# A change to a kernel

A Trainium2 kernel in raw Bass. Each change is traced through the code before it is run; then its result is given, and at the end why.

## The inputs

The reference program's inputs, by name, type and shape:

~~~text
L0_attn_x: float32 [2, 1024, 128]
L0_attn_in_proj_w: float32 [512, 128]
L0_attn_conv_w: float32 [256, 1, 4]
L0_attn_conv_b: float32 [256]
L0_attn_x_proj_w: float32 [96, 256]
L0_attn_dt_proj_w: float32 [256, 64]
L0_attn_dt_proj_b: float32 [256]
L0_attn_A_log: float32 [256, 16]
L0_attn_Dp: float32 [256]
L0_attn_out_proj_w: float32 [128, 256]
L0_ffn_weight: float32 [128, 128]
L0_ffn_bias: float32 [128]
L1_attn_A_log: float32 [16]
L1_attn_B: float32 [16, 128]
L1_attn_C: float32 [128, 16]
L1_attn_D: float32 [128]
L1_attn_W_delta: float32 [128, 128]
L1_attn_b_delta: float32 [128]
L1_ffn_Wr: float32 [128, 8]
L1_ffn_norm_w: float32 [8, 128]
L1_ffn_Wg: float32 [8, 128, 256]
L1_ffn_Wu: float32 [8, 128, 256]
L1_ffn_Wd: float32 [8, 256, 128]
L1_ffn_f_norm: float32 [128]
L1_ffn_fWg: float32 [128, 64]
L1_ffn_fWu: float32 [128, 64]
L1_ffn_fWd: float32 [64, 128]
~~~

## The kernel

This version passes the check below. Parts that the changes do not touch are left out, as marked.

~~~python
from contextlib import ExitStack
import concourse.bass as bass
from concourse import mybir
F32 = mybir.dt.float32
F32R = mybir.dt.float32r
F16 = mybir.dt.float16
BF16 = mybir.dt.bfloat16
F8 = mybir.dt.float8e4
U32 = mybir.dt.uint32
ALU = mybir.AluOpType
ACT = mybir.ActivationFunctionType
AX = mybir.AxisListType
P = 128
BATCH, LENGTH = 2, 1024
TOKENS = BATCH * LENGTH
CHUNK = 512
BLOCKS = CHUNK // P
CHUNKS = TOKENS // CHUNK
PER_BATCH = LENGTH // CHUNK
HALVES = 2
INNER = HALVES * P
STATE = 16
RANK = 64
TAPS = 4
EXPERTS = 8
HIDDEN = 256
SIDE = 64
CAPACITY = 512
LN_EPS = 1e-5
RMS_EPS = 1e-6
UNITS = HALVES * STATE
STEPS = CHUNKS * UNITS
RING = 3
DRIVES = 6
PRODUCTS = 7
NONE = frozenset()
FOURTH = frozenset(range(1, UNITS, 4))
THIRD = frozenset(range(2, UNITS, 3))
ODD = frozenset(range(1, UNITS, 2))
PAIRED = (NONE, NONE, NONE, NONE)
QUARTER = frozenset(range(3, UNITS, 4))
MULTIPLIED = (QUARTER, QUARTER, THIRD, ODD)
ROWS = 4
GROUP = 2
NETS = EXPERTS + 1
EXP_LN = "natural_log_exp_and_others"
GELU = "gelu_and_others"
SILU = "silu_and_others"
PARAMS = {
# ... lines 50 to 59 left out
PARAM_COLS = _n
FIRST_COLS = AT["out_proj"][0]
STEP = tuple(k / HALVES for k in range(UNITS))
PLACES = {
# ... lines 64 to 77 left out
    "tensor": {
# ... lines 79 to 93 left out
        "finish 3": (-11.3131, -10.6667, -10.1818, -9.5354, -7.9192, -7.596, -6.9495, -6.7879, -6.1414, -5.9798, -5.8182, -5.6566, -5.4949, -5.3333, -5.1717, -5.0101, -4.6869, -4.3636, -4.202, -4.0404, -3.7172, -3.3939, -3.2323, -2.9091, -2.5859, -2.4242, -2.101, -1.9394, -1.1313, -0.9697, -0.6465, -0.4848),
        "tail 2": (6.9495, 7.1111, 8.8889, 9.5354, 9.697, 11.1515, 11.4747, 12.1212, 12.4444, 12.9293, 13.2525, 13.7374, 14.2222, 14.3838, 16, 16.1616),
        "gate 2": (14.5455, 14.7071, 15.6768, 16.4848, 16.9697, 17.6162, 18.101, 19.0707, 19.2323, 19.7172, 20.3636, 20.6869, 21.6566, 21.8182, 22.6263, 22.7879, 23.7576),
        "up 2": (15.1919, 15.8384, 16.3232, 17.1313, 17.4545, 18.2626, 18.7475, 19.3939, 19.8788, 20.202, 21.1717, 21.3333, 22.1414, 22.303, 23.1111, 23.2727, 23.596),
        "tail 3": (0.6465, 0.8081, 1.9394, 2.4242, 2.5859, 3.5556, 4.0404, 4.8485, 5.4949, 6.4646, 6.9495, 8.0808, 8.404, 8.5657, 9.8586, 10.0202),
        "down 2": (17.2929, 17.7778, 18.9091, 20.5253, 21.0101, 21.9798, 23.4343, 23.9192, 24.2424),
        "gate 3": (8.7273, 8.8889, 9.0505, 9.2121, 10.6667, 10.8283, 10.9899, 11.1515, 12.1212, 12.4444, 12.6061, 13.5758, 13.7374, 13.899, 15.0303, 15.1919, 15.3535),
        "up 3": (9.3737, 9.5354, 9.697, 10.1818, 10.3434, 10.5051, 11.3131, 11.798, 11.9596, 12.2828, 13.0909, 13.2525, 14.0606, 14.3838, 14.5455, 14.7071, 15.5152),
        "down 3": (11.4747, 11.6364, 12.7677, 12.9293, 13.4141, 14.2222, 14.8687, 15.6768, 15.8384),
    },
    "scalar": {
        "pre 0": (0, 1.0127, 1.2152, 1.6203, 2.0253, 2.6329, 2.8354, 3.038, 3.2405),
        "split": (0.2025, 0.4051, 0.6076, 0.8101, 1.4177, 1.8228, 2.2278, 2.4304),
        "step 0": (3.443, 3.6456, 3.8481, 5.0633, 5.2658, 5.6709, 5.8734, 6.481, 6.6835, 7.0886, 7.2911, 7.4937, 7.6962, 7.8987, 8.1013, 8.3038, 8.5063, 8.7089, 8.9114, 9.1139, 9.3165, 9.9241, 10.1266, 10.3291, 10.5316, 10.7342, 10.9367, 11.1392, 11.3418, 11.5443, 11.7468, 11.9494),
        "pre 1": (-11.9494, -11.7468, -11.5443, -11.3418, -11.1392, -10.5316, -9.9241, -9.7215, -9.1139),
# ... lines 109 to 152 left out
    "vector": {
# ... lines 154 to 177 left out
        "fin 1": (31.2982, 31.8596),
        "gated 3": (0.1404, 5.7544),
        "join 2": (21.4737, 21.8947, 22.3158, 22.5965, 23.1579, 23.4386, 23.7193, 24.2807, 24.4211, 24.5614, 25.1228, 25.2632, 25.6842, 25.8246, 26.1053, 26.386, 26.9474),
        "tail 3": (6.1754, 6.4561, 6.7368, 6.8772, 7.5789, 7.8596, 8, 8.8421, 9.4035, 9.9649, 10.2456, 10.6667, 11.0877, 11.3684, 11.6491, 12.4912),
        "accum 2": (23.0175, 23.2982, 24.1404, 24.7018, 24.9825, 25.5439, 26.5263, 26.807, 27.2281),
        "fin 2": (27.5088, 27.7895),
        "join 3": (11.9298, 12.0702, 12.2105, 12.3509, 12.6316, 12.7719, 13.0526, 13.193, 13.4737, 13.614, 14.0351, 14.3158, 14.4561, 14.7368, 15.0175, 15.1579, 15.2982),
        "accum 3": (12.9123, 13.3333, 13.7544, 13.8947, 14.1754, 14.5965, 14.8772, 15.4386, 15.5789),
        "fin 3": (15.7193, 15.8596),
    },
}
class Marks:
    def __init__(self, sem, names):
        self.sem, self.names = sem, names.split()
        assert len(set(self.names)) == len(self.names)
    def done(self, c, name):
        return c * len(self.names) + self.names.index(name) + 1
def build(nc, x_t, params, w_gate, w_up, w_down, bc_dram, out):
    with ExitStack() as ctx:
        def sb(name, shape, dt=F32):
            return ctx.enter_context(nc.sbuf_tensor(name, shape, dt))
        def bank(name):
            return ctx.enter_context(nc.psum_tensor(name, [P, 512], F32))
        def sem(name):
            return ctx.enter_context(nc.semaphore(name))
        par = sb("par", [P, PARAM_COLS])
        def par_of(name):
            a, w = AT[name]
            return par[:, a:a + w]
# ... lines 207 to 215 left out
        w_in = {k: [sb(f"{k}{part}", [P, EXPERTS, HIDDEN], F32R) for part in range(2)] for k in ("wg", "wu")}
        wd = sb("wd", [P, EXPERTS, 2, P])
# ... lines 218 to 226 left out
        before = sb("before", [P, P], BF16)
# ... lines 228 to 232 left out
        hidden = sb("hidden", [P, 2, 2, CHUNK])
        sp_relu = sb("sp_relu", [P, HALVES, CHUNK])
        acc = sb("acc", [P, BLOCKS, P])
        result = acc
# ... lines 237 to 258 left out
        rstd = sb("rstd", [P, BLOCKS])
# ... lines 260 to 277 left out
        hn_parts = [sb(f"hn_part{part}", [P, CHUNK], F32R) for part in range(2)]
# ... lines 279 to 294 left out
        late = sb("late", [P, BLOCKS, EXPERTS])
        kept = sb("kept", [P, BLOCKS])
        weight0 = sb("weight0", [P, BLOCKS, EXPERTS])
        net_weight = sb("net_weight", [P, BLOCKS, NETS])
# ... lines 299 to 301 left out
        stats4 = sb("stats4", [P, BLOCKS, 6])
        moments4 = sb("moments4", [P, BLOCKS, 2])
        var_log4 = sb("var_log4", [P, BLOCKS])
        rstd4 = sb("rstd4", [P, BLOCKS])
        shift4 = sb("shift4", [P, BLOCKS])
        ps_y = bank("ps_y")
        ps_state = [bank(f"ps_state{i}") for i in range(RING)]
        ps_tail = bank("ps_tail")
        ps_net = [bank("ps_net0"), bank("ps_net1")]
        ps_acc = bank("ps_acc")
        LAST = CHUNKS - 1
        def pre_bank(c, k):
            return (*ps_net, ps_tail, ps_acc, *ps_state)[k] if c == 0 else ps_net[k % 2]
        def banks_of(c):
            return [*ps_net, *ps_state] if c == LAST else ps_net
        def net_place(e, kind, f):
            return 4 * e + 2 * (kind == "wu") + f if e < EXPERTS else 4 * e + (kind == "wu")
        def net_bank(c, e, kind, f):
            banks = banks_of(c)
            return banks[net_place(e, kind, f) % len(banks)]
        def out_bank(c, e):
            return ps_y if c == LAST and e % 2 else ps_acc
        loaded_first = sem("loaded_first")
        loaded_x = [sem(f"loaded_x{c}") for c in range(CHUNKS)]
        loaded_rest = sem("loaded_rest")
        loaded_gate = sem("loaded_gate")
        loaded_up = sem("loaded_up")
        loaded_down = sem("loaded_down")
        stored = sem("stored")
# ... lines 331 to 360 left out
        tail_dve = Marks(sem("tail_dve"), "st1 mo1 sh1 r2 st2 mo2 sh2 rest drive scan keep st3 mo3 sh3 vr msq inv "
                         "lo lg top cen tot tinv probs sort where wf p1 p2 picked late over kept w0 w wsum xw red psum pbef")
        tail_pool = Marks(sem("tail_pool"), "bias")
        l1_pool = Marks(sem("l1_pool"), "b sp")
        l1_dve = Marks(sem("l1_dve"), "b sp")
        gate_pe = sem("gate_pe")
        gelu_act = sem("gelu_act")
        up_pe = sem("up_pe")
        hidden_dve = sem("hidden_dve")
        down_pe = sem("down_pe")
        acc_dve = sem("acc_dve")
        fin_act = Marks(sem("fin_act"), "l rstd result")
        fin_dve = Marks(sem("fin_dve"), "st mo sh")
        def after(eng, marks, c, name):
            eng.wait_ge(marks.sem, marks.done(c, name))
        def delta_made(eng, c, h):
            if c == 0:
                after(eng, first_dve, 0, f"delta{h}")
            else:
                after(eng, delta_pool, c - 1, f"delta{h}")
        def l1_made(eng, c):
            if c == LAST:
                after(eng, l1_dve, 0, "sp")
            else:
                after(eng, l1_pool, c, "sp")
        def tokens(c):
            return c // PER_BATCH, c % PER_BATCH * CHUNK
        def block_of(ap, j):
            return ap[:, j * P:(j + 1) * P]
        def multiplied(g):
            return g % UNITS in MULTIPLIED[g // UNITS]
        def absorbed(g):
            return g % UNITS + 1 in PAIRED[g // UNITS]
        def count(which, g):
            return sum(map(which, range(g + 1)))
        def by_pool(g):
            return multiplied(g)
        def by_vector(g):
            return not multiplied(g)
        def summed(g):
            return not absorbed(g)
        def paired(g):
            return g % UNITS in PAIRED[g // UNITS]
        def made(eng, g):
            if multiplied(g):
                eng.wait_ge(product_pool, count(by_pool, g))
            else:
                eng.wait_ge(product_dve, count(by_vector, g))
        def added(eng, g):
            if absorbed(g):
                eng.wait_ge(pair_pool, count(paired, g + 1))
            else:
                eng.wait_ge(y_pe, count(summed, g))
        def carried(eng, g):
            which = by_pool if multiplied(g) else by_vector
            eng.wait_ge(carry_pool if multiplied(g) else carry_dve,
                        sum(which(i) for i in range(g + 1) if i // UNITS % PER_BATCH == 0))
        def blocks_of(ap):
            return ap.rearrange("p (j d) -> p j d", j=BLOCKS)
        def run(engine, **parts):
            places = PLACES[engine]
            order = sorted((STATE * c + at, c, i, k) for i, kind in enumerate(parts)
                           for c in range(1 if kind == "split" else CHUNKS)
                           for k, at in enumerate(places[f"{kind} {c}" if f"{kind} {c}" in places else kind]))
            for i in range(len(parts)):
                mine = [(c, k) for _, c, j, k in order if j == i]
                assert mine == sorted(mine)
            kinds = list(parts.values())
            for _, c, i, k in order:
                kinds[i](c, k)
        block = ctx.enter_context(nc.Block())
        @block.sync
        def _(sp):
            sp.dma_start(par[:, 0:FIRST_COLS], params[:, 0:FIRST_COLS]).then_inc(loaded_first, 16)
            for c in range(CHUNKS):
                b, t0 = tokens(c)
                sp.dma_start(x_in[:, b, TAPS - 1 + t0:TAPS - 1 + t0 + CHUNK],
                             x_t[:, c * CHUNK:(c + 1) * CHUNK]).then_inc(loaded_x[c], 16)
                if c == 0:
                    sp.dma_start(par[:, FIRST_COLS:], params[:, FIRST_COLS:]).then_inc(loaded_rest, 16)
            sp.dma_start(w_loaded["wg"], w_gate).then_inc(loaded_gate, 16)
            sp.dma_start(w_loaded["wu"], w_up).then_inc(loaded_up, 16)
            sp.dma_start(wd[:], w_down).then_inc(loaded_down, 16)
            def pair(m, ring, arrived, row, used):
                c, r = divmod(m, UNITS // 2)
                n = 2 * r % STATE
                if m >= ROWS:
                    for g in (2 * (m - ROWS), 2 * (m - ROWS) + 1):
                        used(sp, g)
                if r == 0:
                    sp.wait_ge(rows_out, 16 * (c + 1))
                sp.dma_start(ring[:, m % ROWS, :, :],
                             bc_dram[c % 2, None, row + n:row + n + 2, :].broadcast_to([P, 2, CHUNK])).then_inc(arrived[m % ROWS], 16)
            def driven(eng, g):
                eng.wait_ge(drive_pool, g + 1)
            def pre(c, k):
                if k == 4:
                    after(sp, pre_act, c, "low")
                    if c >= 2:
                        for i in range(ROWS):
                            sp.wait_ge(b_in[i], 16 * (UNITS // 2 // ROWS) * (c - 1))
                            sp.wait_ge(c_in[i], 16 * (UNITS // 2 // ROWS) * (c - 1))
                    sp.dma_start(bc_dram[c % 2], low[RANK:RANK + 2 * STATE, :]).then_inc(rows_out, 16)
            def step(c, k):
                g = c * UNITS + k
                if g == 0:
                    for m in range(ROWS - 1):
                        pair(m, b_row, b_in, 0, driven)
                        if m < ROWS - 2:
                            pair(m, c_row, c_in, STATE, made)
                if g % 2 == 0:
                    if g // 2 + ROWS - 2 < STEPS // 2:
                        pair(g // 2 + ROWS - 2, c_row, c_in, STATE, made)
                    if g // 2 + ROWS - 1 < STEPS // 2:
                        pair(g // 2 + ROWS - 1, b_row, b_in, 0, driven)
            def fin(c, k):
                after(sp, fin_act, c, "result")
                sp.dma_start(out[c * CHUNK:(c + 1) * CHUNK, :].rearrange("(j t) d -> t j d", j=BLOCKS),
                             result[:, :, :]).then_inc(stored, 16)
            run("sync", pre=pre, step=step, fin=fin)
            sp.wait_ge(stored, 16 * CHUNKS)
        @block.tensor
        def _(pe):
            mm, turn = nc.tensor.matmul, nc.tensor.transpose
            def setup():
                after(pe, setup_dve, 0, "diag")
                for h in range(HALVES):
                    for k in range(TAPS):
                        last = mm(block_of((ps_y, ps_acc)[h][:, :], k), in_x[:, h, :], conv_diag[:, h, k, :], start=True, stop=True)
                    last.then_inc(setup_pe.sem, 1)
            def pre(c, k):
# ... lines 492 to 496 left out
                if k < 2:
# ... lines 498 to 502 left out
                    if c > 2 and k == 0:
                        pe.wait_ge(gelu_act, 2 * NETS * (c - 2))
                        pe.wait_ge(hidden_dve, 2 * NETS * (c - 2))
                    pe.wait_ge(loaded_x[c], 16)
                    for tap in range(TAPS):
# ... lines 508 to 524 left out
            def finish(c, k):
                g = c * UNITS + k
                h, n = divmod(k, STATE)
                if n == 0:
# ... lines 529 to 531 left out
                    else:
                        pe.wait_ge(gated_dve, c * HALVES + h)
                    mm(ps_y[:, :], skip_diag[:, h, :], u[:, c % 2, h, :], start=True, stop=False).then_inc(skip_pe, 1)
                if absorbed(g):
                    return
                if paired(g):
                    pe.wait_ge(pair_pool, count(paired, g))
                else:
                    made(pe, g)
                mm(ps_y[:, :], ident, product[:, g % PRODUCTS, :], start=False, stop=(n == STATE - 1)).then_inc(y_pe, 1)
            def tail(c, k):
                q = c % 2
# ... lines 544 to 571 left out
                if k == 6:
                    after(pe, tail_act, c, "x2t")
                    mm(ps_tail[:, :], par_of("l1_delta"), x2_t[:, :], start=True, stop=True).then_inc(tail_pe.sem, 1)
                if k == 7:
                    after(pe, tail_act, c, "relu")
                    mm(ps_tail[0:STATE, :], par_of("l1_b"), x2_t[:, :], start=True, stop=True).then_inc(tail_pe.sem, 1)
                if k == 8:
                    after(pe, tail_act, c, "bx")
                    l1_made(pe, c)
                    mm(ps_tail[0:STATE, :], mean_w[:, :], l1_sp[:, :], start=True, stop=True).then_inc(tail_pe.sem, 1)
                if k == 9:
                    after(pe, tail_act, c, "decay")
# ... lines 584 to 608 left out
                        mm(o, before[:, :], picked[:, j, :], start=True, stop=False)
                        for i in range(j):
                            mm(o, ones[:, :], picked[:, i, :], start=False, stop=False)
                        last = mm(o, ones[:, :], picked_before[:, :], start=False, stop=True)
                    last.then_inc(tail_pe.sem, 1)
            def room(c, e, kind, f):
                place = net_place(e, kind, f) - len(banks_of(c))
                if place < 0:
                    return
                was, i = divmod(place, 4)
                m = NETS * c + was
                if i < 2:
                    pe.wait_ge(gelu_act, 2 * m + i + 1)
                else:
                    pe.wait_ge(hidden_dve, 2 * m + i - 1)
            def layer_in(c, kind, e, f):
                for i, (wp, hp) in enumerate(((0, 0), (0, 1), (1, 0))):
                    last = mm(net_bank(c, e, kind, f)[:, :], w_in[kind][wp][:, e, f * P:(f + 1) * P], hn_parts[hp][:, :],
                              start=(i == 0), stop=(i == 2))
                return last
            def gate(c, i):
                e, f = divmod(i, 2)
                if i == 0:
                    after(pe, tail_act, c, "hi")
                    after(pe, tail_dve, c, "lo")
                    if c + 2 < CHUNKS:
                        after(pe, pre_act, c + 2, "relu1")
                    if c == 0:
                        pe.wait_ge(split_dve, 2 * EXPERTS)
                        after(pe, setup_dve, 0, "side_u")
                        pe.wait_ge(loaded_down, 16)
                    if c:
                        pe.wait_ge(hidden_dve, 2 * NETS * c)
                        pe.wait_ge(gelu_act, 2 * NETS * c)
                room(c, e, "wg", f)
                if e == EXPERTS:
                    mm(net_bank(c, e, "wg", 0)[0:SIDE, :], side_g[:, :], hn_t[:, :], start=True, stop=True).then_inc(gate_pe, 2)
                else:
                    layer_in(c, "wg", e, f).then_inc(gate_pe, 1)
            def up(c, i):
                e, f = divmod(i, 2)
                if i == 0:
                    pe.wait_ge(gate_pe, 2 * NETS * c + 2)
                room(c, e, "wu", f)
                if e == EXPERTS:
                    mm(net_bank(c, e, "wu", 0)[0:SIDE, :], side_u[:, :], hn_t[:, :], start=True, stop=True).then_inc(up_pe, 2)
                else:
                    layer_in(c, "wu", e, f).then_inc(up_pe, 1)
            def down(c, e):
                m = NETS * c + e
                pe.wait_ge(hidden_dve, 2 * m + 2)
                if e == 0:
                    if c:
                        pe.wait_ge(acc_dve, NETS * c)
                elif c < LAST or e > 1:
                    pe.wait_ge(acc_dve, m - (c == LAST))
                for j in range(BLOCKS):
                    for f in range(2 if e < EXPERTS else 1):
                        if e < EXPERTS:
                            last = mm(block_of(out_bank(c, e)[:, :], j), hidden[:, m % 2, f, j * P:(j + 1) * P], wd[:, e, f, :],
                                      start=(f == 0), stop=(f == 1))
                        else:
                            last = mm(block_of(out_bank(c, e)[:, :], j), hidden[0:SIDE, m % 2, 0, j * P:(j + 1) * P],
                                      par_of("side_d")[0:SIDE, :], start=True, stop=True)
                last.then_inc(down_pe, 1)
            setup()
            run("tensor", pre=pre, finish=finish, tail=tail, gate=gate, up=up, down=down)
        @block.scalar
        def _(act):
            table = [None]
            def use(name):
                if table[0] != name:
                    nc.scalar.preload_act_table_set(name)
                    table[0] = name
            def do(marks, out_, in_, func, **kw):
                nc.scalar.activation(out_, in_, func, **kw).then_inc(marks.sem, 1)
            def copy(marks, out_, in_, **kw):
                nc.scalar.copy(out_, in_, **kw).then_inc(marks.sem, 1)
            def setup():
                use(EXP_LN)
                act.wait_ge(loaded_first, 16)
                act.wait_ge(pool_const, 3)
                do(setup_act, decay_rate[:, :, :], par_of("a_log").rearrange("p (h n) -> p h n", h=HALVES), ACT.Exp)
                act.wait_ge(loaded_rest, 16)
                do(setup_act, l1_rate[:, :], par_of("l1_a_log")[0:STATE, :], ACT.Exp)
                for h in range(HALVES):
                    after(act, setup_pe, 0, f"conv{h}")
                    copy(setup_act, conv_proj[:, h, :, :], (ps_y, ps_acc)[h][:, :].rearrange("p (k d) -> p k d", k=TAPS))
# ... lines 697 to 738 left out
            def split(c, e):
                for kind, loaded in (("wg", loaded_gate), ("wu", loaded_up)):
                    act.wait_ge(loaded, 16)
                    nc.scalar.mul(w_in[kind][0][:, e, :], w_loaded[kind][:, e, :],
                                  par_of("norm_w")[:, e:e + 1]).then_inc(split_act, 1)
            def step(c, k):
                g = c * UNITS + k
# ... lines 746 to 761 left out
            def rsqrt(marks, c, log, log_name, in_, eps_, out_):
                do(marks, log, in_, ACT.Ln, bias=eps_)
                after(act, marks, c, log_name)
                do(marks, out_, log, ACT.Exp, scale=-0.5)
            def normalise(marks, out_, of, scales, shifts):
                for j in range(BLOCKS):
                    last = nc.scalar.activation(out_[:, j, :], of(j), ACT.Identity,
                                                bias=shifts[:, j:j + 1], scale=scales[:, j:j + 1])
                last.then_inc(marks.sem, 1)
            def tail(c, k):
# ... lines 772 to 826 left out
                if k == 13:
                    after(act, tail_pe, c, "hnt")
                    if c:
                        act.wait_ge(gate_pe, 2 * NETS * c)
                        act.wait_ge(up_pe, 2 * NETS * c)
                    copy(tail_act, hn_t[:, :], ps_tail[:, :])
                    copy(tail_act, hn_parts[0][:, :], ps_tail[:, :])
# ... lines 834 to 837 left out
                if k == 16:
                    after(act, tail_dve, c, "xw")
                    if c:
                        act.wait_ge(stored, 16 * c)
                    for j in range(BLOCKS):
                        last = nc.scalar.mul(acc[:, j, :], x3[:, j, :], x_weight[:, j:j + 1])
                    last.then_inc(tail_act.sem, 1)
            def gate(c, i):
                e, f = divmod(i, 2)
                m = NETS * c + e
                rows, inc = (P, 1) if e < EXPERTS else (SIDE, 2)
                use(GELU)
                act.wait_ge(gate_pe, 2 * m + f + inc)
                if m >= GROUP:
                    act.wait_ge(hidden_dve, 2 * (m - GROUP) + 2)
                nc.scalar.activation(gelu[0:rows, m % GROUP, f, :], net_bank(c, e, "wg", f)[0:rows, :], ACT.Gelu).then_inc(gelu_act, inc)
            def fin(c, k):
                if k == 0:
                    use(EXP_LN)
                    after(act, fin_dve, c, "mo")
                    rsqrt(fin_act, c, var_log4[:, :], "l", moments4[:, :, 1], eps[:, 0:1], rstd4[:, :])
                if k == 1:
                    after(act, fin_dve, c, "sh")
                    normalise(fin_act, result, lambda j: acc[:, j, :], rstd4, shift4)
            setup()
            run("scalar", pre=pre, split=split, step=step, tail=tail, gate=gate, fin=fin)
        @block.gpsimd
        def _(pool):
# ... lines 866 to 868 left out
            def settle(c, h):
                q = c % 2
                if c == 0:
                    return
                after(pool, rest_dve, c, f"rest{h}")
                after(pool, pre_act, c, f"relu{h}")
                nc.gpsimd.tensor_tensor(delta[:, q, h, :], sp_relu[:, h, :], delta[:, q, h, :],
                                        ALU.subtract).then_inc(delta_pool.sem, 1)
                after(pool, delta_pool, c - 1, f"b{h}")
                after(pool, pre_act, c, f"ln{h}")
                nc.gpsimd.tensor_tensor(delta[:, q, h, :], delta[:, q, h, :], sp_ln[:, h, :],
                                        ALU.add).then_inc(delta_pool.sem, 1)
            def make_du(c, h):
                delta_made(pool, c, h)
                if c:
                    pool.wait_ge(drive_pool, UNITS * (c - 1) + STATE * (h + 1))
                nc.gpsimd.tensor_tensor(du[:, h, :], delta[:, c % 2, h, :], u[:, c % 2, h, :], ALU.mult).then_inc(du_pool, 1)
# ... lines 886 to 901 left out
            def tail(c, k):
                if k == 2:
                    after(pool, tail_act, c, "x1")
                    nc.gpsimd.tensor_tensor(x1_bias[:, :, :], x1[:, :, :],
                                            par_of("ffn_b")[:, None, :].broadcast_to([P, BLOCKS, P]),
                                            ALU.add).then_inc(tail_pool.sem, 1)
                if k == 7 and c < LAST:
                    after(pool, tail_dve, c, "rest")
                    after(pool, tail_act, c, "relu")
                    nc.gpsimd.tensor_tensor(l1_sp[:, :], l1_relu, l1_sp[:, :], ALU.subtract).then_inc(l1_pool.sem, 1)
                    after(pool, l1_pool, c, "b")
                    after(pool, tail_act, c, "ln")
                    nc.gpsimd.tensor_tensor(l1_sp[:, :], l1_sp[:, :], l1_ln, ALU.add).then_inc(l1_pool.sem, 1)
            def multiply(c, k):
                g = c * UNITS + k
# ... lines 917 to 928 left out
            def pair(c, k):
                g = c * UNITS + k
                if not paired(g):
                    return
                made(pool, g - 1)
                made(pool, g)
                nc.gpsimd.tensor_tensor(product[:, g % PRODUCTS, :], product[:, (g - 1) % PRODUCTS, :],
                                        product[:, g % PRODUCTS, :], ALU.add).then_inc(pair_pool, 1)
            run("gpsimd", settle=settle, du=make_du, step=step, multiply=multiply, pair=pair, tail=tail)
        @block.vector
        def _(dve):
            v = nc.vector
            def do(marks, ins):
                ins.then_inc(marks.sem, 1)
            def own(marks, c, name):
                dve.wait_ge(marks.sem, marks.done(c, name))
            def setup():
                dve.wait_ge(loaded_first, 16)
                for h in range(HALVES):
                    for k in range(TAPS):
                        i = h * TAPS + k
                        last = v.tensor_scalar(conv_diag[:, h, k, :], ident, conv_w[:, i:i + 1], None, ALU.mult)
                do(setup_dve, last)
                do(setup_dve, v.memset(x_in[:, :, 0:TAPS - 1], 0.0))
                for h in range(HALVES):
                    last = v.tensor_scalar(skip_diag[:, h, :], ident, skip[:, h:h + 1], None, ALU.mult)
                do(setup_dve, last)
                dve.wait_ge(loaded_rest, 16)
                after(dve, setup_act, 0, "l1_exp")
                v.tensor_scalar(l1_rate[:, :], l1_rate[:, :], -1.0, None, ALU.mult)
                do(setup_dve, v.tensor_scalar(decay_rate[:, :, :], decay_rate[:, :, :], -1.0, None, ALU.mult))
                do(setup_dve, v.memset(ones[:, :], 1.0))
                w = par_of("ffn_w")
                do(setup_dve, v.tensor_scalar(ffn_t[:, :], w, 128.0, -128.0, ALU.min, ALU.max))
                own(setup_dve, 0, "clip")
                do(setup_dve, v.tensor_copy(ffn_small[:, :], ffn_t[:, :], saturate=False))
                do(setup_dve, v.tensor_scalar(ffn_t2[:, :], w, 448.0, -448.0, ALU.min, ALU.max))
                own(setup_dve, 0, "clip_half")
                do(setup_dve, v.tensor_scalar(ffn_half[:, :], ffn_t2[:, :], 0.5, None, ALU.mult, saturate=False))
                own(setup_dve, 0, "half_a")
                do(setup_dve, v.tensor_scalar(ffn_big[:, :], ffn_half[:, :], 2.0, None, ALU.mult))
                do(setup_dve, v.tensor_copy(ffn_t[:, :], ffn_small[:, :]))
                do(setup_dve, v.tensor_tensor(ffn_t3[:, :], ffn_t2[:, :], ffn_t2[:, :], ALU.mult))
                own(setup_dve, 0, "mask")
                do(setup_dve, v.tensor_tensor(ffn_big[:, :], ffn_big[:, :], ffn_t[:, :], ALU.subtract))
                own(setup_dve, 0, "diff")
                do(setup_dve, v.scalar_tensor_tensor(ffn_t3[:, :], ffn_t3[:, :], 4096.0, ffn_big[:, :], ALU.is_ge, ALU.mult))
                own(setup_dve, 0, "mix")
                do(setup_dve, v.tensor_tensor(ffn_q[:, :], ffn_t3[:, :], ffn_t[:, :], ALU.add))
                do(setup_dve, v.tensor_copy(before[:, :], par_of("before")))
                do(setup_dve, v.scalar_tensor_tensor(l1_diag[:, :], ident, par_of("l1_d"), ident, ALU.mult, ALU.add))
                do(setup_dve, v.tensor_scalar(side_g[:, :], par_of("side_g"), par_of("f_norm"), None, ALU.mult))
                do(setup_dve, v.tensor_scalar(side_u[:, :], par_of("side_u"), par_of("f_norm"), None, ALU.mult))
                v.memset(picked_before[:, :], 0.0)
                v.memset(picked_sum[:, :], 0.0)
            def split(c, e):
                norm = par_of("norm_w")[:, e:e + 1]
                for i, (kind, loaded) in enumerate((("wg", loaded_gate), ("wu", loaded_up))):
                    high, low_part = (x[:, e, :] for x in w_in[kind])
                    dve.wait_ge(loaded, 16)
                    dve.wait_ge(split_act, 2 * e + i + 1)
                    v.scalar_tensor_tensor(low_part, w_loaded[kind][:, e, :], norm, high, ALU.mult,
                                           ALU.subtract).then_inc(split_dve, 1)
            def make_delta(c, h):
                q = c % 2
                after(dve, pre_act, c, f"one{h}")
                do(rest_dve, v.scalar_tensor_tensor(delta[:, q, h, :], delta[:, q, h, :], 1.0, sp_exp[:, :],
                                                    ALU.subtract, ALU.subtract))
                if c:
                    return
                own(rest_dve, c, f"rest{h}")
                do(first_dve, v.tensor_tensor(delta[:, q, h, :], sp_relu[:, h, :], delta[:, q, h, :], ALU.subtract))
                own(first_dve, c, f"b{h}")
                after(dve, pre_act, c, f"ln{h}")
                do(first_dve, v.tensor_tensor(delta[:, q, h, :], delta[:, q, h, :], sp_ln[:, h, :], ALU.add))
            def step(c, k):
                g = c * UNITS + k
                h, n = divmod(k, STATE)
                first = c % PER_BATCH == 0
                dve.wait_ge(drive_pool, g + 1)
                if not first:
                    carried(dve, g - UNITS)
                dve.wait_ge(decay_act, g + 1)
                state = ps_state[g % RING]
                v.tensor_tensor_scan(drive[:, g % DRIVES, :] if multiplied(g) else state[:, :], state[:, :], drive[:, g % DRIVES, :],
                                     0.0 if first else carry[:, h, n:n + 1], ALU.mult, ALU.add).then_inc(state_dve, 1)
# ... lines 1015 to 1029 left out
            def gated(c, h):
                added(dve, UNITS * c + STATE * (h + 1) - 1)
                v.tensor_tensor(res_gate[:, c % 2, h, :], res_gate[:, c % 2, h, :], ps_y[:, :], ALU.mult).then_inc(gated_dve, 1)
            def layer_norm_stats(marks, c, of, st, mo):
                for j in range(BLOCKS):
                    last = v.bn_stats(stats[:, j, :], of(j))
                do(marks, last)
                own(marks, c, st)
                for j in range(BLOCKS):
                    last = v.bn_aggr(moments[:, j, :], stats[:, j, :])
                do(marks, last)
            def layer_norm_shift(marks, act_marks, c, r, means, scales, shifts):
                after(dve, act_marks, c, r)
                do(marks, v.scalar_tensor_tensor(shifts[:, :], means, -1.0, scales[:, :], ALU.mult, ALU.mult))
            def each(ap):
                return ap[:, :, None].broadcast_to([P, BLOCKS, EXPERTS])
            def tail(c, k):
# ... lines 1047 to 1095 left out
                if k == 12:
                    after(dve, tail_act, c, "hi")
                    if c:
                        dve.wait_ge(gate_pe, 2 * NETS * c)
                        dve.wait_ge(up_pe, 2 * NETS * c)
                    do(tail_dve, v.tensor_tensor(hn_parts[1][:, :], ps_tail[:, :], hn_parts[0][:, :], ALU.subtract))
                if k == 13:
# ... lines 1103 to 1133 left out
                if k == 15:
# ... lines 1135 to 1140 left out
                    if c:
                        dve.wait_ge(acc_dve, NETS * c)
                    do(tail_dve, v.tensor_reduce(overflow, late[:, :, :], AX.X, ALU.max))
                    own(tail_dve, c, "over")
# ... lines 1145 to 1152 left out
                    do(tail_dve, v.tensor_reduce(picked_new[:, :], picked[:, :, :].rearrange("p j e -> p e j"), AX.X, ALU.add))
                    own(tail_dve, c, "red")
                    do(tail_dve, v.tensor_tensor(picked_sum[:, :], picked_sum[:, :], picked_new[:, :], ALU.add))
                    own(tail_dve, c, "psum")
                    do(tail_dve, v.tensor_copy(picked_before[:, :], picked_sum[:, :]))
            def join(c, i):
                e, f = divmod(i, 2)
                m = NETS * c + e
                rows, inc = (P, 1) if e < EXPERTS else (SIDE, 2)
                if m >= 2:
                    dve.wait_ge(down_pe, m - 1)
                dve.wait_ge(gelu_act, 2 * m + f + inc)
                dve.wait_ge(up_pe, 2 * m + f + inc)
                v.tensor_tensor(hidden[0:rows, m % 2, f, :], gelu[0:rows, m % GROUP, f, :],
                                net_bank(c, e, "wu", f)[0:rows, :],
                                ALU.mult).then_inc(hidden_dve, inc)
            def accum(c, e):
                m = NETS * c + e
                dve.wait_ge(down_pe, m + 1)
                if e:
                    dve.wait_ge(acc_dve, m)
                else:
                    after(dve, tail_act, c, "acc")
                for j in range(BLOCKS):
                    last = v.scalar_tensor_tensor(acc[:, j, :], block_of(out_bank(c, e)[:, :], j), net_weight[:, j, e:e + 1],
                                                  acc[:, j, :], ALU.mult, ALU.add)
                last.then_inc(acc_dve, 1)
            def fin(c, k):
                if k == 0:
                    dve.wait_ge(acc_dve, NETS * (c + 1))
                    for j in range(BLOCKS):
                        last = v.bn_stats(stats4[:, j, :], acc[:, j, :])
                    do(fin_dve, last)
                    own(fin_dve, c, "st")
                    for j in range(BLOCKS):
                        last = v.bn_aggr(moments4[:, j, :], stats4[:, j, :])
                    do(fin_dve, last)
                if k == 1:
                    layer_norm_shift(fin_dve, fin_act, c, "rstd", moments4[:, :, 0], rstd4, shift4)
            setup()
            run("vector", delta=make_delta, split=split, step=step, finish=finish, gated=gated, tail=tail, join=join, accum=accum, fin=fin)
def kernel(**inputs):
# ... lines 1195 to 1198 left out
    def halves(w):
        return w.reshape(HALVES, P, -1).transpose(1, 0, 2).reshape(P, -1)
    def padded(w):
        return np.concatenate([w, np.zeros((P - w.shape[0], w.shape[1]), w.dtype)])
# ... lines 1203 to 1241 left out
    ins = [nc.dram_tensor(k, w.shape, F32, kind="ExternalInput").ap() for k, w in arrays.items()]
    ins.append(nc.dram_tensor("bc_dram", (2, 2 * STATE, CHUNK), F32, kind="Internal").ap())
    out = nc.dram_tensor("out", (TOKENS, P), F32, kind="ExternalOutput").ap()
# ... lines 1245 to 1248 left out
~~~

## The check

Each version is built for the chip and then run in the instruction-level simulator with its race detector on. The run must end, and the outputs must be finite and agree with the reference within bounds. A version can fail by a data race, a semaphore race, a deadlock, NaN or inf, wrong values, a read of memory that it has not written, or a refusal by the build. The simulator fills memory that was never written with NaN and refuses most reads of bytes that still belong to an earlier tile. The race detector takes semaphore waits and drains, with what follows from them, as order. Queue order serves between TensorE's matmuls and transposes, except in the row-tile case below; on another engine it does not order a compute instruction's write after an earlier compute instruction's read, whatever the distance. It also counts as data races, when nothing orders them, two engines on one PSUM bank and 32-partition quadrant, reads included; two matmuls from different row tiles of one tiling mode into one bank and quadrant; and two Pool instructions in which different Q7 cores both read or both write the same 16 partitions, the cores being counted from each operand's start partition. A wait on an engine's compute instruction covers its earlier compute instructions. Most reads of SBUF or PSUM bytes last written under another tensor's name are refused, padding included.

## Change 1, to the kernel above

~~~diff
--- before.py
+++ after.py
@@ -314,11 +314,21 @@
             return (*ps_net, ps_tail, ps_acc, *ps_state)[k] if c == 0 else ps_net[k % 2]
         def banks_of(c):
             return [*ps_net, *ps_state] if c == LAST else ps_net
-        def net_place(e, kind, f):
-            return 4 * e + 2 * (kind == "wu") + f if e < EXPERTS else 4 * e + (kind == "wu")
-        def net_bank(c, e, kind, f):
+        def turn_of(c, i):
+            return (0, 0) if c == LAST and i == 0 else divmod(i + (c == LAST), 2)
+        def is_side(c, p):
+            return p == (0 if c == LAST else EXPERTS)
+        def net_of(c, p):
+            return p if c < LAST else EXPERTS if p == 0 else p - 1
+        def net_place(c, p, kind, f):
+            if is_side(c, p):
+                return 4 * p + (kind == "wu")
+            return 4 * p - 2 * (c == LAST) + 2 * (kind == "wu") + f
+        def net_bank(c, p, kind, f):
             banks = banks_of(c)
-            return banks[net_place(e, kind, f) % len(banks)]
+            return banks[net_place(c, p, kind, f) % len(banks)]
+        def last_bank(j):
+            return (ps_tail, ps_acc, ps_state[RING - 1], ps_y)[j]
         def out_bank(c, e):
             return ps_y if c == LAST and e % 2 else ps_acc
         loaded_first = sem("loaded_first")
@@ -368,9 +378,11 @@
         up_pe = sem("up_pe")
         hidden_dve = sem("hidden_dve")
         down_pe = sem("down_pe")
+        last_pe = sem("last_pe")
         acc_dve = sem("acc_dve")
         fin_act = Marks(sem("fin_act"), "l rstd result")
         fin_dve = Marks(sem("fin_dve"), "st mo sh")
+        end_dve = Marks(sem("end_dve"), "acc0 st0 acc1 mo0 st1 acc2 mo1 st2 acc3 mo2 st3 mo3 half1 half2")
         def after(eng, marks, c, name):
             eng.wait_ge(marks.sem, marks.done(c, name))
         def delta_made(eng, c, h):
@@ -474,11 +486,18 @@
                     if g // 2 + ROWS - 1 < STEPS // 2:
                         pair(g // 2 + ROWS - 1, b_row, b_in, 0, driven)
             def fin(c, k):
+                if c == LAST:
+                    for half in range(2):
+                        after(sp, end_dve, 0, f"half{half + 1}")
+                        t0 = c * CHUNK + half * 2 * P
+                        sp.dma_start(out[t0:t0 + 2 * P, :].rearrange("(j t) d -> t j d", j=2),
+                                     result[:, 2 * half:2 * half + 2, :]).then_inc(stored, 16)
+                    return
                 after(sp, fin_act, c, "result")
                 sp.dma_start(out[c * CHUNK:(c + 1) * CHUNK, :].rearrange("(j t) d -> t j d", j=BLOCKS),
                              result[:, :, :]).then_inc(stored, 16)
             run("sync", pre=pre, step=step, fin=fin)
-            sp.wait_ge(stored, 16 * CHUNKS)
+            sp.wait_ge(stored, 16 * (CHUNKS + 1))
         @block.tensor
         def _(pe):
             mm, turn = nc.tensor.matmul, nc.tensor.transpose
@@ -612,10 +631,13 @@
                         last = mm(o, ones[:, :], picked_before[:, :], start=False, stop=True)
                     last.then_inc(tail_pe.sem, 1)
             def room(c, e, kind, f):
-                place = net_place(e, kind, f) - len(banks_of(c))
+                place = net_place(c, e, kind, f) - len(banks_of(c))
                 if place < 0:
                     return
-                was, i = divmod(place, 4)
+                if c == LAST and place < 2:
+                    pe.wait_ge(hidden_dve if place else gelu_act, 2 * NETS * c + 2)
+                    return
+                was, i = divmod(place + 2 * (c == LAST), 4)
                 m = NETS * c + was
                 if i < 2:
                     pe.wait_ge(gelu_act, 2 * m + i + 1)
@@ -623,11 +645,11 @@
                     pe.wait_ge(hidden_dve, 2 * m + i - 1)
             def layer_in(c, kind, e, f):
                 for i, (wp, hp) in enumerate(((0, 0), (0, 1), (1, 0))):
-                    last = mm(net_bank(c, e, kind, f)[:, :], w_in[kind][wp][:, e, f * P:(f + 1) * P], hn_parts[hp][:, :],
+                    last = mm(net_bank(c, e, kind, f)[:, :], w_in[kind][wp][:, net_of(c, e), f * P:(f + 1) * P], hn_parts[hp][:, :],
                               start=(i == 0), stop=(i == 2))
                 return last
             def gate(c, i):
-                e, f = divmod(i, 2)
+                e, f = turn_of(c, i)
                 if i == 0:
                     after(pe, tail_act, c, "hi")
                     after(pe, tail_dve, c, "lo")
@@ -641,16 +663,16 @@
                         pe.wait_ge(hidden_dve, 2 * NETS * c)
                         pe.wait_ge(gelu_act, 2 * NETS * c)
                 room(c, e, "wg", f)
-                if e == EXPERTS:
+                if is_side(c, e):
                     mm(net_bank(c, e, "wg", 0)[0:SIDE, :], side_g[:, :], hn_t[:, :], start=True, stop=True).then_inc(gate_pe, 2)
                 else:
                     layer_in(c, "wg", e, f).then_inc(gate_pe, 1)
             def up(c, i):
-                e, f = divmod(i, 2)
+                e, f = turn_of(c, i)
                 if i == 0:
                     pe.wait_ge(gate_pe, 2 * NETS * c + 2)
                 room(c, e, "wu", f)
-                if e == EXPERTS:
+                if is_side(c, e):
                     mm(net_bank(c, e, "wu", 0)[0:SIDE, :], side_u[:, :], hn_t[:, :], start=True, stop=True).then_inc(up_pe, 2)
                 else:
                     layer_in(c, "wu", e, f).then_inc(up_pe, 1)
@@ -662,14 +684,24 @@
                         pe.wait_ge(acc_dve, NETS * c)
                 elif c < LAST or e > 1:
                     pe.wait_ge(acc_dve, m - (c == LAST))
+                ends = c == LAST and e == EXPERTS
+                if ends:
+                    after(pe, tail_dve, c, "late")
                 for j in range(BLOCKS):
-                    for f in range(2 if e < EXPERTS else 1):
-                        if e < EXPERTS:
-                            last = mm(block_of(out_bank(c, e)[:, :], j), hidden[:, m % 2, f, j * P:(j + 1) * P], wd[:, e, f, :],
-                                      start=(f == 0), stop=(f == 1))
-                        else:
-                            last = mm(block_of(out_bank(c, e)[:, :], j), hidden[0:SIDE, m % 2, 0, j * P:(j + 1) * P],
-                                      par_of("side_d")[0:SIDE, :], start=True, stop=True)
+                    bank_ = last_bank(j) if ends else out_bank(c, e)
+                    if ends and j == BLOCKS - 1:
+                        pe.wait_ge(acc_dve, m)
+                    if is_side(c, e):
+                        last = mm(block_of(bank_[:, :], j), hidden[0:SIDE, m % 2, 0, j * P:(j + 1) * P],
+                                  par_of("side_d")[0:SIDE, :], start=True, stop=True)
+                    else:
+                        for f in range(2):
+                            last = mm(block_of(bank_[:, :], j), hidden[:, m % 2, f, j * P:(j + 1) * P],
+                                      wd[:, net_of(c, e), f, :], start=(f == 0), stop=(f == 1))
+                    if ends:
+                        last.then_inc(last_pe, 1)
+                if ends:
+                    return
                 last.then_inc(down_pe, 1)
             setup()
             run("tensor", pre=pre, finish=finish, tail=tail, gate=gate, up=up, down=down)
@@ -843,9 +875,9 @@
                         last = nc.scalar.mul(acc[:, j, :], x3[:, j, :], x_weight[:, j:j + 1])
                     last.then_inc(tail_act.sem, 1)
             def gate(c, i):
-                e, f = divmod(i, 2)
+                e, f = turn_of(c, i)
                 m = NETS * c + e
-                rows, inc = (P, 1) if e < EXPERTS else (SIDE, 2)
+                rows, inc = (SIDE, 2) if is_side(c, e) else (P, 1)
                 use(GELU)
                 act.wait_ge(gate_pe, 2 * m + f + inc)
                 if m >= GROUP:
@@ -854,9 +886,12 @@
             def fin(c, k):
                 if k == 0:
                     use(EXP_LN)
-                    after(act, fin_dve, c, "mo")
+                    if c == LAST:
+                        after(act, end_dve, 0, "mo3")
+                    else:
+                        after(act, fin_dve, c, "mo")
                     rsqrt(fin_act, c, var_log4[:, :], "l", moments4[:, :, 1], eps[:, 0:1], rstd4[:, :])
-                if k == 1:
+                if k == 1 and c < LAST:
                     after(act, fin_dve, c, "sh")
                     normalise(fin_act, result, lambda j: acc[:, j, :], rstd4, shift4)
             setup()
@@ -1156,9 +1191,9 @@
                     own(tail_dve, c, "psum")
                     do(tail_dve, v.tensor_copy(picked_before[:, :], picked_sum[:, :]))
             def join(c, i):
-                e, f = divmod(i, 2)
+                e, f = turn_of(c, i)
                 m = NETS * c + e
-                rows, inc = (P, 1) if e < EXPERTS else (SIDE, 2)
+                rows, inc = (SIDE, 2) if is_side(c, e) else (P, 1)
                 if m >= 2:
                     dve.wait_ge(down_pe, m - 1)
                 dve.wait_ge(gelu_act, 2 * m + f + inc)
@@ -1168,16 +1203,52 @@
                                 ALU.mult).then_inc(hidden_dve, inc)
             def accum(c, e):
                 m = NETS * c + e
+                if c == LAST and e == EXPERTS:
+                    accum_last(m)
+                    return
+                net = net_of(c, e)
                 dve.wait_ge(down_pe, m + 1)
                 if e:
                     dve.wait_ge(acc_dve, m)
                 else:
                     after(dve, tail_act, c, "acc")
                 for j in range(BLOCKS):
-                    last = v.scalar_tensor_tensor(acc[:, j, :], block_of(out_bank(c, e)[:, :], j), net_weight[:, j, e:e + 1],
+                    last = v.scalar_tensor_tensor(acc[:, j, :], block_of(out_bank(c, e)[:, :], j), net_weight[:, j, net:net + 1],
                                                   acc[:, j, :], ALU.mult, ALU.add)
                 last.then_inc(acc_dve, 1)
+            def accum_last(m):
+                net = EXPERTS - 1
+                def add(j):
+                    dve.wait_ge(last_pe, j + 1)
+                    if j == 0:
+                        dve.wait_ge(acc_dve, m)
+                    do(end_dve, v.scalar_tensor_tensor(acc[:, j, :], block_of(last_bank(j)[:, :], j), net_weight[:, j, net:net + 1],
+                                                       acc[:, j, :], ALU.mult, ALU.add))
+                def count(j):
+                    own(end_dve, 0, f"acc{j}")
+                    do(end_dve, v.bn_stats(stats4[:, j, :], acc[:, j, :]))
+                def mean(j):
+                    own(end_dve, 0, f"st{j}")
+                    do(end_dve, v.bn_aggr(moments4[:, j, :], stats4[:, j, :]))
+                add(0)
+                count(0)
+                for j in range(1, BLOCKS):
+                    add(j)
+                    mean(j - 1)
+                    count(j)
+                mean(BLOCKS - 1)
             def fin(c, k):
+                if c == LAST:
+                    if k == 0:
+                        return
+                    after(dve, fin_act, c, "rstd")
+                    own(end_dve, 0, "mo3")
+                    for j in range(BLOCKS):
+                        last = v.tensor_scalar(result[:, j, :], acc[:, j, :], moments4[:, j, 0:1], rstd4[:, j:j + 1],
+                                               ALU.subtract, ALU.mult)
+                        if j % 2:
+                            do(end_dve, last)
+                    return
                 if k == 0:
                     dve.wait_ge(acc_dve, NETS * (c + 1))
                     for j in range(BLOCKS):
~~~

### Trace

1. The diff, hunk by hunk.
 - Helpers: `turn_of`, `is_side`, `net_of`, a new `net_place`/`net_bank`, and `last_bank`. They touch banks ps_net, ps_state, ps_tail, ps_acc and ps_y.
 - New semaphores `last_pe` and `end_dve` (14 marks).
 - Sync `fin`: the last chunk stores in two halves, and the final wait becomes 16 * 5 on `stored`.
 - PE `room`, `layer_in`, `gate`, `up`: the last chunk runs the side net at position 0 and experts 0 to 7 at positions 1 to 8.
 - PE `down`: the last position spreads over four banks and counts on `last_pe`.
 - Scalar `gate` and `fin`: new turns, a wait on "mo3", and no normalise in the last chunk.
 - Vector `join`, `accum`, `accum_last`, `fin`: new turns, and statistics per block.
 - `PLACES` is not touched.

2. Turns in chunk 3. `turn_of(3, 0)` = (0,0). For i = 1 the result is divmod(2,2) = (1,0), for i = 2 (1,1), for i = 3 divmod(4,2) = (2,0), for i = 9 (5,0), and for i = 16 divmod(17,2) = (8,1). That is 17 turns, and both "gate 3" and "up 3" have 17 entries. For c < 3 the functions reduce to the old `divmod(i, 2)` and the old places, so chunks 0 to 2 keep their behaviour.

3. Bank places in chunk 3, with five banks net0, net1, state0, state1, state2. Side: gate place 0 (net0), up place 1 (net1). Position 1: gate 2, 3 (state0, state1), up 4, 5 (state2, net0). Position 2: gate 6, 7 (net1, state0), up 8, 9 (state1, state2). Position 8: gate 30, 31 and up 32, 33.

4. Is the value that `room` waits for the right release? For place 5, `place` = 0, so the wait is `gelu_act` >= 2*27+2 = 56, which is the side gelu (increment 2 from 54). For place 6, `place` = 1, so the wait is `hidden_dve` >= 56, the side join. For place 7, divmod(4,4) = (1,0), so the wait is `gelu_act` >= 2*28+1 = 57, the gelu of position 1, f = 0. For place 9, divmod(6,4) = (1,2), so the wait is `hidden_dve` >= 57, the join of position 1, f = 0. Place 33 gives 28, then divmod(30,4) = (7,2), so `hidden_dve` >= 2*34+1 = 69, the reader of place 28 (position 7 up, f = 0). Each names the correct former reader.

5. Can PE reach the producer of each wait? PE issues by place, and the two lists start
 `"gate 3": (8.7273, 8.8889, 9.0505, 9.2121, 10.6667, ...`
 `"up 3": (9.3737, 9.5354, ...`.
 All carry the same offset STATE * 3 = 48, so `run` sorts gate 0, 1, 2, 3 ahead of up 0. The four gates have places 0, 2, 3 and 6.
 - gate 0: `place` = -5, no room wait. It raises `gate_pe` from 54 to 56.
 - gate 1 and gate 2: places 2 and 3, no room wait. `gate_pe` becomes 57, then 58.
 - gate 3: position 2, f = 0, place 6, `place` = 1. The line `pe.wait_ge(hidden_dve if place else gelu_act, 2 * NETS * c + 2)` waits for `hidden_dve` >= 56.

6. Who raises `hidden_dve` to 56? Chunks 0 to 2 each add 16 + 2 = 18, so it stands at 54; gate 0 of chunk 3 also waits for exactly 54. The only further increment comes from `join`. join(3,0) has m = 27, f = 0, inc = 2, and it waits `dve.wait_ge(up_pe, 2 * m + f + inc)`, that is `up_pe` >= 56. `up_pe` is 54 after chunk 2, and it gains 2 only from up(3,0). That matmul stands at 57.3737 in PE's order, behind gate 3 at 57.2121. PE is held at gate 3's wait, so up(3,0) is never issued. Could another join supply the count? join(3,1) stands behind join(3,0) on the Vector queue and needs `up_pe` >= 57, so no.

7. Did the old order have the same cycle? Its gates 0 to 3 had places 0, 1, 4, 5. Only place 5 had a room wait, `gelu_act` >= 55, met by the first gelu, which needs only gate 0. The old sequence therefore needed no up before gate 3. Removing one gate place at the front while giving net1 to the side up is what moved place 6 onto the fourth gate turn.

8. Is anything broken before that point? Gate 1 now writes state0 before `up` begins. The scans that read and wrote the state banks precede tail 3's "lo" on Vector, and ScalarE's decay work precedes "hi"; gate 0 waits on both, and a wait covers that engine's earlier instructions. GpSimd cannot access PSUM, as the Trainium skill's PSUM page states. Gate 0's waits for `hidden_dve` and `gelu_act` at 54 release net0 from chunk 2. The stuck wait is reached without an unordered access in the printed lines. Parts of step, finish and tail are left out and are not relied on beyond this.

9. The remaining places, briefly. Would `down` at position 8 be ordered? Its `acc_dve` wait is m - 1 = 34 for ps_acc, and block 3 on ps_y waits for 35, the accum of position 7. State2 (place 4 + 5k, last used at place 29) is position 7 up, f = 1, whose reader is join with `hidden_dve` 70; down position 8 waits for 72. ps_tail is covered by the wait on "late" if its last reader lies earlier on Vector; those lines are left out.

10. `accum_last` marks run acc0, st0, acc1, mo0, st1, acc2, mo1, st2, acc3, mo2, st3, mo3. The code issues add 0, count 0, then add, mean, count per block, then mean 3, which matches. `fin` adds half1 after block 1 and half2 after block 3. `rstd` follows "mo3" through ScalarE. The five stores give 80, equal to the final wait.

11. Weighing. The counts, the accumulation and the stores are consistent, but PE's fourth gate of the last chunk waits for the side join, which needs an up matmul queued later on PE itself. This holds on every schedule, because both orders are fixed by the printed places and each engine meets its waits in order. Forecast: the run stops in a deadlock in chunk 3, at the room wait for `hidden_dve` >= 56.

Verdict before the run: it deadlocks (chance of passing: 3 in 100).

### Result

The version deadlocked.

~~~text
DeadlockException: Deadlock detected!
simulate(): machine quiescent with 11 timeline(s) still parked — deadlock:
  Core 0: PE waits for DVE, DVE waits for PE.
  Core 0: PE is stuck at I-1798 (Matmult, kernel.py:648): hidden_dve (Sem151) is 54 and must be >= 56. DVE I-5517 (TensorTensor, kernel.py:1201) would add 2, but comes 1 instruction after I-5516, where DVE is stuck; 16 more instructions would add to it.
  Core 0: DVE is stuck at I-5516 (EventSemaphore, just before kernel.py:1201): up_pe (Sem150) is 54 and must be >= 56. PE I-1802 (Matmult, kernel.py:676) would add 2, but comes 4 instructions after I-1798, where PE is stuck; 16 more instructions would add to it.
  Core 0: ACT is stuck at I-3010 (EventSemaphore, just before kernel.py:885): gate_pe (Sem148) is 58 and must be >= 59. PE I-1800 (Matmult, kernel.py:648) would add 1, but comes 2 instructions after I-1798, where PE is stuck; 13 more instructions would add to it.
  Core 0: PL is stuck at I-5695 (EventSemaphore, just after kernel.py:940): barrier_Pool_Activation_PE_DVE_SP_gather (Sem96) is 0 and must be >= 4. ACT I-5686 (Drain, just after kernel.py:716) would add 1, but comes 41 instructions after I-3010, where ACT is stuck; 3 more instructions would add to it.
  Core 0: SP is stuck at I-466 (DMACopy, kernel.py:497): fin_act (Sem155) is 8 and must be >= 9. ACT 
~~~

## Trying a fix

Steps 5 and 6 found it: PE's I-1798 is gate turn 3, waiting for hidden_dve (54) to reach 56; DVE's I-5516 wants up_pe (54) at 56, which PE's I-1802 would supply. The unchanged chunk 3 lists suit only the old turns.

~~~diff
--- before.py
+++ after.py
@@ -98,7 +98,7 @@
         "tail 3": (0.6465, 0.8081, 1.9394, 2.4242, 2.5859, 3.5556, 4.0404, 4.8485, 5.4949, 6.4646, 6.9495, 8.0808, 8.404, 8.5657, 9.8586, 10.0202),
         "down 2": (17.2929, 17.7778, 18.9091, 20.5253, 21.0101, 21.9798, 23.4343, 23.9192, 24.2424),
-        "gate 3": (8.7273, 8.8889, 9.0505, 9.2121, 10.6667, 10.8283, 10.9899, 11.1515, 12.1212, 12.4444, 12.6061, 13.5758, 13.7374, 13.899, 15.0303, 15.1919, 15.3535),
-        "up 3": (9.3737, 9.5354, 9.697, 10.1818, 10.3434, 10.5051, 11.3131, 11.798, 11.9596, 12.2828, 13.0909, 13.2525, 14.0606, 14.3838, 14.5455, 14.7071, 15.5152),
-        "down 3": (11.4747, 11.6364, 12.7677, 12.9293, 13.4141, 14.2222, 14.8687, 15.6768, 15.8384),
+        "gate 3": (8.7273, 8.8889, 9.0505, 9.697, 10.1818, 10.8283, 10.9899, 11.6364, 11.798, 12.2828, 12.4444, 13.2525, 13.5758, 14.0606, 14.3838, 15.0303, 15.1919),
+        "up 3": (9.2121, 9.3737, 9.5354, 10.3434, 10.6667, 11.1515, 11.4747, 11.9596, 12.1212, 12.6061, 13.0909, 13.7374, 13.899, 14.5455, 14.7071, 15.3535, 15.5152),
+        "down 3": (10.5051, 11.3131, 12.7677, 12.9293, 13.4141, 14.2222, 14.8687, 15.6768, 15.8384),
     },
     "scalar": {
~~~

PE now issues gates and ups by bank place. Swapping only gate 3 and up 0 would strand up 5 (place 12) ahead of gate 4 (place 7), and join 3 needs down 0, queued behind up 6; hence down 0 and 1 move too. Walked through down 8, the printed waits close no cycle. ScalarE's chunk 3 places are left out: a tail 16 placed after gelu 9 would still deadlock. Likely it is earlier; the omitted tail lines remain a smaller risk. Chance of passing: 84 in 100.

The patched version passed the check.

The run confirms that the rewritten "gate 3", "up 3" and "down 3" rows let every queue finish; the patched version was not run on a chip. The patch cures the fault: it reorders issue and leaves every wait in place. It gives up the early run of ups before gate 4 and puts downs 0 and 1 earlier. The new order follows bank place with one exception: up 0 (place 1) comes after gates 1 and 2 (places 2 and 3). That down 0 had to move is arithmetic which no run tested alone. The reason given covers only down 0: the first turn on PE that needs down 1 is up 8 (place 17, through join 5), and down 1 stood ahead of up 8 at its old place too. The forecast guessed at ScalarE's left-out chunk 3 places.

## Why change 1 failed

The rule that decides the case is that a queue cannot pass a wait whose count can be reached only after something that lies behind it on that same queue, here by way of Vector's join. It follows from the code and the message. Before the change, place 5 was the only one of the first four gate places with a room wait, and the first gelu met it without any up.

A chip would hang too: the Trainium skill's "Debugging Trainium Hangs" page names unsatisfiable semaphore waits as a cause, and its TensorE page keeps matmuls in program order.

The trace in hindsight. The forecast was right, and steps 5 and 6 decided it. Step 8 leans on left-out lines for the scans standing before "lo" and the decay work before "hi", and step 9 leaves the last reader of ps_tail open. The failing run did not reach the last `down`. The patched version keeps those lines, so its pass settles that doubt and the `end_dve` counts for the simulator only.

To carry over. When a change renumbers bank places but leaves a hand-written issue order alone, work out for each turn that reuses a bank which reader it waits for, and check that everything this reader needs from the waiting engine, directly or through other engines, is issued earlier on that engine's own queue.
